# A change to a kernel

A Trainium2 kernel in raw Bass. Each change is traced through the code before it is run; then its result is given, and at the end why.

## The inputs

The reference program's inputs, by name, type and shape:

~~~text
x: float32 [4, 512, 256]
ctx_1024: float32 [4, 512, 256]
mask_Bx1x1xS2_if0: int32 [4, 1, 1, 512]
g_xattn: float32 [1]
g_ffn: float32 [1]
L0_xattn_wq: float32 [256, 256]
L0_xattn_bq: float32 [256]
L0_xattn_wk: float32 [256, 256]
L0_xattn_bk: float32 [256]
L0_xattn_wv: float32 [256, 256]
L0_xattn_bv: float32 [256]
L0_xattn_gqw: float32 [512, 1]
L0_xattn_gkw: float32 [512, 1]
L0_xattn_wo: float32 [256, 256]
L0_xattn_bo: float32 [256]
L0_ffn_Wq: float32 [256, 256]
L0_ffn_bq: float32 [256]
L0_ffn_Wk: float32 [256, 256]
L0_ffn_bk: float32 [256]
L0_ffn_Wv: float32 [256, 256]
L0_ffn_bv: float32 [256]
L0_ffn_Wo: float32 [256, 256]
L0_ffn_bo: float32 [256]
L0_ffn_router_w: float32 [256, 1]
L0_ffn_router_b: float32 [1]
L0_ffn_W1: float32 [4, 256, 1024]
L0_ffn_b1: float32 [4, 1024]
L0_ffn_W2: float32 [4, 1024, 256]
L0_ffn_b2: float32 [4, 256]
L0_ffn_ln1_g: float32 [256]
L0_ffn_ln1_b: float32 [256]
L0_ffn_ln2_g: float32 [256]
L0_ffn_ln2_b: float32 [256]
~~~

## The kernel

This version passes the check below. Parts that the changes do not touch are left out, as marked.

~~~python
import numpy as np
import concourse.bass as bass
from concourse import mybir
from contextlib import ExitStack
fp32 = mybir.dt.float32
fp32r = mybir.dt.float32r
int32 = mybir.dt.int32
uint32 = mybir.dt.uint32
ALU = mybir.AluOpType
ACT = mybir.ActivationFunctionType
AX = mybir.AxisListType
def gated_block_kernel(nc, x, ctx, g_xattn, g_ffn, wq, bq, wk, bk, wv, bv, gqw, gkw, wo, bo,
                       Wq, Bq, Wk, Bk, Wv, Bv, Wo, Bo, router_w, router_b, W1, b1, W2, b2,
                       ln1_g, ln1_b, ln2_g, ln2_b, out):
    B, S, D = x.shape
    H = 16
    DH = D // H
    E, _, F = W1.shape
    P = 128
    TT = S // P
    KD = D // P
    NT = B * TT
    NTOK = B * S
    NF = F // P
    EPS = 1e-5
    SCALE = DH ** -0.5
    G = 4
# ... lines 28 to 34 stand in the diff
    m_dram = nc.dram_tensor("m_dram", (2, 32, 4, 32), fp32, kind="Internal").ap()
    res_dram = nc.dram_tensor("res_dram", (NTOK, D), fp32, kind="Internal").ap()
    tok_dram = nc.dram_tensor("tok_dram", (NTOK, 2 * D), fp32, kind="Internal").ap()
    xf_dram, x1_dram = tok_dram[:, 0:D], tok_dram[:, D:2 * D]
    es = ExitStack()
    with es:
        def sb(name, shape, dt=fp32):
            return es.enter_context(nc.sbuf_tensor(name, shape, dt))
# ... lines 43 to 48 left out
        rows_bc = sb("rows_bc", [P, 9, D])
        BO, BO2, BV, G1, B1, RW, G2, B2, GRW = range(9)
        b1_col = sb("b1_col", [P, E * NF])
# ... lines 52 to 55 left out
        gsum = sb("gsum", [P, 4])
        bG = sb("bG", [P, 2 * KD])
        gqw_col, cols = columns[:, 0:TT], columns[:, TT:TT + 5 * KD].rearrange("p (i k) -> p i k", k=KD)
        ident = sb("ident", [P, P])
# ... lines 60 to 80 left out
        dots, means, rstds = sb("dots", [P, NT]), sb("means", [P, NT]), sb("rstds", [P, NT])
        keys = sb("keys", [P, NT])
        b2_bc = sb("b2_bc", [P, E, D])
        with ExitStack() as attention:
# ... lines 85 to 96 left out
            QS = att("QS", [P, H // 2, S], fp32r)
            KS = att("KS", [P, H // 2, S], fp32r)
# ... lines 99 to 104 left out
        xin, cin = xc[:, 0:TT, :], xc[:, TT:2 * TT, :]
        xT, cT = xcT[:, 0:KD, :], xcT[:, KD:2 * KD, :]
        oT = oC[:, 0:KD, :]
        W2_sb = [xc, xcT[:, :, :].rearrange("p k (h d) -> p (k h) d", d=D), oC[:, :, :].rearrange("p k (h d) -> p (k h) d", d=D), w_first]
        hid = t_a[:, :, :].rearrange("p t d -> p (t d)").rearrange("p (r f n) -> p r f n", r=2, f=2)
        W1_lo = sb("W1_lo", [P, E * KD, F], fp32r)
# ... lines 111 to 120 stand in the diff
        not_first = sb("not_first", [P, E, NT])
        least = sb("least", [P, E])
        thresholds = sb("thresholds", [P, NTOK // SLOT])
        lo_is, hi_is = sb("lo_is", [P, P]), sb("hi_is", [P, COLS])
        token_id = sb("token_id", [P, NT])
        slot_x = sb("slot_x", [P, SA, 2 * D])
# ... lines 127 to 133 stand in the diff
        ids, load_ids = sb("ids", [P, SA + COLS], int32), sb("load_ids", [P, COLS], int32)
        ids_now, load_next_ids = sb("ids_now", [P, SA], int32), sb("load_next_ids", [P, SA], int32)
        r_int, r_int2 = sb("r_int", [P, NT], int32), sb("r_int2", [P, NT], int32)
        r_f = sb("r_f", [P, NT])
        onehot, upto, place = sb("onehot", [P, E, NT]), sb("upto", [P, E, NT]), sb("place", [P, E, NT])
        n_over = sb("n_over", [P, E, NTOK // SLOT])
        n_slots, ends, base = sb("n_slots", [P, E]), sb("ends", [P, E]), sb("base", [P, E])
        ends_i = sb("ends_i", [P, E], int32)
# ... lines 142 to 144 left out
        amax = [psum(f"amax{i}", [P, 512]) for i in range(3)]
        sc, side = [[psum(f"{n}{i}", [P, 512]) for i in range(2)] for n in ("sc", "side")]
        pv = psum("pv", [P, 512])
        BANKS = side + sc + amax + [pv]
        OUT_BANKS = sc + side
        SEMS = {}
        def sems(names):
            return [SEMS.setdefault(n, sem(n)) for n in names.split()]
# ... lines 153 to 155 left out
        pool_ready, stack_ready, v1_ready, consts_ready, gates_ready = sems("pool_ready stack_ready v1_ready consts_ready gates_ready")
# ... lines 157 to 162 left out
        xT_done, cT_done, sT_done, hi_done, lo_done, v_done, max_done, mneg_done, mT_done = sems(
            "xT_done cT_done sT_done hi_done lo_done v_done max_done mneg_done mT_done")
        m_stored, x1_stored, res_stored, xf_stored, r_loaded = sems("m_stored x1_stored res_stored xf_stored r_loaded")
        m_loaded, qk_stored, stack_loaded = sems("m_loaded0 m_loaded1"), sems("qk_stored0 qk_stored1 qk_stored2 qk_stored3"), sems("stack0 stack1 stack2 stack3")
        sc_full, exp_done, pv_done, av_done, rec_done, an_done, aT_done = sems("sc_full exp_done pv_done av_done rec_done an_done aT_done")
        r_done, dot_done, xn_done, xfm_done, xf_done, keys_ready = sems("r_done dot_done xn_done xfm_done xf_done keys_ready")
        w2_loaded, route_step, onehot_done, counts_full, ends_ready, tok_id = sems(
            "w2_loaded route_step onehot_done counts_full ends_ready tok_id")
        x1_kept, x1_held, slot_ids, slot_free, xb_ready, slot_out, out_stored, slot_T, slot_xh, slot_xT_done = sems(
# ... lines 172 to 186 stand in the diff
            return (sc + side)[u % 4] if u >= WIDE else sc[u % 2]
        def maximum_of(m):
            return m // 16, m // 8 % 2, m // 2 % 4, 1 - m % 2
        def rows_of(c, n):
            return slice(64 * c, 64 * c + n)
        UNITS = 16 * G
# ... lines 193 to 216 left out
        EARLY = [(w, part) for w in (0, 1, 3) for part in range(2)]
        SPLITS = {202 + 4 * i: i for i in range(2 * 3)}
        SECOND_LAYERS = {144 + 10 * i: i for i in range(2 * E)}
        END = B * UNITS
# ... lines 221 to 229 left out
        def at(table, u):
# ... lines 231 to 359 left out
        def pool_program(pool):
# ... lines 361 to 401 left out
            def residual(b):
                pool.wait_ge(sT_full, b * 2 + 2)
                for t in range(TT):
                    nc.gpsimd.tensor_tensor(t_a[:, t, :], t_a[:, t, :], rows_bc[:, BO2, :], ALU.add).then_inc(res_done, 1)
                pool.wait_ge(res_done, b * TT + TT)
                pool.dma_start(token_rows(res_dram, b), t_a[:, :, :]).then_inc(res_stored, 16)
# ... lines 408 to 442 left out
            def split_early(w, part):
                n = (KD, NF)[w % 2] // 2
                whole, high, low = [t[:, part * n:(part + 1) * n, :] for t in expert_weights(w)]
                if (w, part) == EARLY[0][:2]:
                    pool.wait_ge(w_early, EARLY_LOADS * 16)
                    pool.wait_ge(pv_done, (B - 1) * 16)
                    for j in range(4):
                        pool.wait_ge(qk_stored[j], B * 16)
                nc.gpsimd.tensor_copy(high, whole).then_inc(early_split, 1)
# ... lines 452 to 468 stand in the diff
                pool.wait_ge(rec_done, b * G + g + 1)
                wait(pool, aT_done, b * 2 + g // 2)
                nc.gpsimd.tensor_tensor(an[:, :, g % 2, :], av_v[:, :, 0:DH], rec[:, :].unsqueeze(2).broadcast_to([P, S // 32, DH]), ALU.mult).then_inc(an_done, 1)
            for u in range(END + OVER):
                for b, what in at(GPSIMD, u):
                    if what[0] == "an":
# ... lines 475 to 482 left out
                        store_x1(b)
                    elif what == "residual":
                        residual(b)
                    elif what == "ln2":
                        ffn_scale(b)
                    elif what == "xf":
# ... lines 489 to 502 stand in the diff
            for v, first in ((gqw.rearrange("s o -> (s o)"), 0), (bq, 4), (bk, 6), (bv, 8), (Bq, 10), (Bk, 12)):
                n = v.shape[0] // P
                act.dma_start(column_rows[first:first + n, :], v.rearrange("(k p) -> k p", p=P)).then_inc(columns_loaded, 16)
            act.dma_start(w_sb["wv"][:, :, :], wv.rearrange("(k p) n -> p k n", p=P)).then_inc(wv_loaded, 16)
            act.wait_ge(columns_full, 1)
            nc.scalar.activation(columns[:, :], amax[2][:, 0:14], ACT.Identity).then_inc(columns_done, 1)
            def side_work(task, i, b):
                bank = BANKS[bank_of(task, i, b)]
# ... lines 511 to 556 left out
        def dve_program(dve):
# ... lines 558 to 726 left out
            for task, i in (("gv", 0), ("V", 0), ("Q", 0), ("V", 1), ("Q", 1)):
                side_work(task, i, 1)
            for m in range(16, AHEAD):
                row_maximum(m)
            side_work("Y", 0, 1)
# ... lines 732 to 745 stand in the diff
            tail_dve(dve)
        def pe_program(pe):
            last_use = [None] * len(BANKS)
            def transposes(bank, src, c, full, ready=None, b=0):
                for t in range(TT):
                    if ready is not None and c == 0:
                        pe.wait_ge(ready, t + 1 + b * TT)
                    last = nc.tensor.transpose(bank[:, t * P:(t + 1) * P], src[:, t, c * P:(c + 1) * P], ident[:, :])
                last.then_inc(full, 1)
            def features_out(bank, w, c, src, k, full):
                last = nc.tensor.matmul(bank[:, :], w[:, k, c * P:(c + 1) * P], src[:, k, :], start=(k == 0), stop=(k == KD - 1))
                if k == KD - 1:
                    last.then_inc(full, 1)
            def tokens_out(bank, w, j, src, tt, full):
                t = 2 * j + tt
                for k in range(KD):
                    last = nc.tensor.matmul(bank[:, tt * D:(tt + 1) * D], src[:, k, t * P:(t + 1) * P], w[:, k, :], start=(k == 0), stop=(k == KD - 1))
                if tt == 1:
                    last.then_inc(full, 1)
            def side_work(task, i, half, b):
                bank = BANKS[bank_of(task, i, b)]
# ... lines 767 to 776 left out
                elif task == "gv":
                    pe.wait_ge(xT_done, b * 2 + 2)
                    pe.wait_ge(csum_done, b * 2 + 2)
                    for a, (w, s) in enumerate((("wq", xsum), ("wk", csum))):
                        for c in range(KD):
                            for k in range(KD):
                                last = nc.tensor.matmul(bank[:, a * KD + c:a * KD + c + 1], w_sb[w][:, k, c * P:(c + 1) * P], s[:, k:k + 1], start=(k == 0), stop=(k == KD - 1))
# ... lines 784 to 821 left out
            def weighted_values(r):
# ... lines 823 to 828 left out
                for hh in range(HG):
                    pair, c = pair_of(g % G, hh)
                    last = nc.tensor.matmul(pv[32 * hh:32 * hh + 32, :], V1[b % 2][:, kc, 8 * c + pair, :],
# ... lines 832 to 873 left out
            for u in range(END + OVER):
                if u % 2 == 0:
                    for c in range(2):
                        if u + c < END:
                            score(u + c)
                        if u + c + AHEAD < END:
                            score_for_maxima(u + c + AHEAD)
                r = u - (PV_AFTER_WIDE if u >= WIDE else PV_AFTER)
                if r % 4 == 0 and 0 <= r < END:
                    weighted_values(r // 4)
                for b, (task, i, half) in at(BLOCKS, u):
# ... lines 885 to 890 stand in the diff
            for k in range(KD):
                pe.wait_ge(aT_done, (B - 1) * 2 + k + 1)
                for t in range(TT):
                    last = nc.tensor.matmul(OUT_BANKS[t][:, 0:D], aT[:, k, t * P:(t + 1) * P], w_sb["Wo"][:, k, :], start=(k == 0), stop=(k == KD - 1))
                    if k == KD - 1:
                        last.then_inc(last_O, 1)
                    if k == KD - 1 and t >= 1 and t + 1 < TT:
                        plus_residual(t + 1)
                if k == 0:
# ... lines 900 to 908 stand in the diff
                return [W1_sb[:, e * KD:(e + 1) * KD, :], W1_hi[e][:, :, :], W1_lo[:, e * KD:(e + 1) * KD, :]]
            return [W2_sb[e][:, :, :], W2_hi[e][:, :, :], W2_lo[:, e * NF:(e + 1) * NF, :]]
# ... lines 911 to 917 stand in the diff
        def split_weights(eng, ops, done, which):
            for w in which:
# ... lines 920 to 937 stand in the diff
                nc.gpsimd.tensor_tensor(rstd[0][:, 0:SA], var_eps[:, 0:SA], mhalf[:, 0:SA], ALU.pow).then_inc(slot_rstd, 1)
            def send(n):
                for a in range(SA):
                    pool.wait_ge(slot_out, n * SA + a + 2)
                    pool.sem_inc(pool_passed, 1)
                    nc.gpsimd.indirect_dma_start(out_rows, bass.IndirectOffsetOnAxis(ap=ids_now[:, a:a + 1], axis=0), slot_z[:, a, :], None,
                                                 bounds_check=NTOK - 1, oob_is_err=False).then_inc(out_stored, 16)
# ... lines 945 to 947 left out
            def next_out(n):
                sent(n)
                nc.gpsimd.tensor_copy(ids_now[:, :], ids[:, bass.ds(n * SA, SA)]).then_inc(slot_ids, 1)
                pool.wait_ge(slot_ids, n * 2 + 2)
                pool.sem_inc(pool_passed, 1)
            def keep_x1(n):
                nc.gpsimd.tensor_copy(slot_x1[:, :, :], next_x1[:, :, :]).then_inc(x1_kept, 1)
            def hold_x1(n):
# ... lines 956 to 963 stand in the diff
                        pool.sem_inc(pool_passed, 1)
                    hold_x1(i)
                    nc.gpsimd.tensor_copy(load_next_ids[:, :], load_ids[:, bass.ds(i * SA + SA, SA)]).then_inc(slot_ids, 1)
                    pool.wait_ge(slot_ids, i * 2 + 1)
                    pool.sem_inc(pool_passed, 1)
                    pool.wait_ge(x1_held, i + 1)
                    pool.sem_inc(pool_passed, 1)
# ... lines 971 to 977 left out
                    send(i)
            keep_x1(end)
            pool.sem_inc(slot_ids, 1)
            finish(end)
            next_out(end)
# ... lines 983 to 1014 stand in the diff
            dve.wait_ge(bn_done, B * 3 * TT)
            step = [0]
            def link(ins):
                step[0] += 1
                ins.then_inc(route_step, 1)
                dve.wait_ge(route_step, step[0])
            link(nc.vector.scalar_tensor_tensor(keys[:, :], means[:, :], gsum[:, 2:3], dots[:, :], ALU.mult, ALU.subtract))
# ... lines 1022 to 1026 left out
            dve.wait_ge(pool_ready, POOL_CONSTS + 2)
            link(nc.vector.tensor_tensor(r_f[:, :], r_int[:, :], keys[:, :], ALU.is_gt))
            link(nc.vector.tensor_tensor(r_int2[:, :], r_int[:, :], r_f[:, :], ALU.subtract))
            link(nc.vector.tensor_scalar(r_int[:, :], r_int2[:, :], E - 1, None, ALU.bitwise_and))
            nc.vector.tensor_tensor(onehot[:, :, :], r_int[:, :].unsqueeze(1).broadcast_to([P, E, NT]), expert_id[:, :].unsqueeze(2).broadcast_to([P, E, NT]), ALU.is_equal).then_inc(onehot_done, 1)
            for t in range(TT):
                nc.vector.scalar_tensor_tensor(t_r[:, t, :], OUT_BANKS[t][:, 0:D], mv[2][:, t, 0:1], rows_bc[:, G1, :], ALU.subtract, ALU.mult).then_inc(xg1_done, 1)
# ... lines 1034 to 1039 stand in the diff
            link(nc.vector.tensor_tensor_scan(ends[:, :], ones[:, 0:E], n_slots[:, :], 0.0, ALU.mult, ALU.add))
            nc.vector.tensor_copy(ends_i[:, :], ends[:, :]).then_inc(ends_ready, 1)
            nc.vector.tensor_tensor(place[:, :, :], upto[:, :, :], pv[:, 0:E * NT].rearrange("p (e t) -> p e t", e=E), ALU.add).then_inc(route_step, 1)
            step[0] += 1
            link(nc.vector.tensor_tensor(base[:, :], ends[:, :], n_slots[:, :], ALU.subtract))
            link(nc.vector.scalar_tensor_tensor(place[:, :, :], base[:, :].unsqueeze(2).broadcast_to([P, E, NT]), float(SLOT), place[:, :, :], ALU.mult, ALU.add))
            link(nc.vector.tensor_tensor(place[:, :, :], place[:, :, :], onehot[:, :, :], ALU.mult))
# ... lines 1047 to 1051 left out
            def low_hot(t):
                nc.vector.tensor_tensor(lo_hot[:, t:t + 4, :], lo_is[:, :].unsqueeze(1).broadcast_to([P, 4, P]), lo_i[:, t:t + 4].unsqueeze(2).broadcast_to([P, 4, P]), ALU.is_equal).then_inc(hot_done, 1)
            low_hot(0)
            dve.wait_ge(hot_done, 1)
            nc.vector.tensor_tensor(hi_hot[:, 1, :, :], hi_hot[:, 0, :, :].bitcast(fp32), token_id[:, :].unsqueeze(2).broadcast_to([P, NT, COLS]), ALU.mult).then_inc(hot_done, 1)
            for t in range(1, TT):
                low_hot(4 * t)
# ... lines 1059 to 1071 stand in the diff
                nc.vector.tensor_tensor(low, hid[:, q % 2, :, :], high.bitcast(fp32), ALU.subtract).then_inc(hid_split, 1)
            def residual(n):
                dve.wait_ge(xb_ready, n + 1)
                dve.wait_ge(slot_out, n * SA + 1)
                dve.wait_ge(y_full, n + 1)
                nc.vector.tensor_tensor(slot_y[:, 0, :], amax[0][:, 0:D], slot_xb[:, 0, :], ALU.add).then_inc(z_step, 1)
# ... lines 1078 to 1087 stand in the diff
                    nc.vector.bn_stats(stats[:, a, :], slot_y[:, a, :]).then_inc(z_step, 1)
                dve.wait_ge(z_step, n * 8 + 4)
                dve.sem_inc(dve_passed, 1)
                for a in range(SA):
                    nc.vector.bn_aggr(mv[0][:, a, :], stats[:, a, :]).then_inc(slot_mv, 1)
                dve.wait_ge(slot_mv, n * SA + SA)
                nc.vector.tensor_scalar(var_eps[:, 0:SA], mv[0][:, 0:SA, 1], EPS, None, ALU.add).then_inc(slot_ve, 1)
            def layernorm(n):
                dve.wait_ge(slot_rstd, n + 1)
                for a in range(SA):
                    nc.vector.tensor_scalar(slot_y[:, a, :], slot_y[:, a, :], mv[0][:, a, 0:1], rstd[0][:, a:a + 1], ALU.subtract, ALU.mult).then_inc(z_step, 1)
                for a in range(SA):
                    dve.wait_ge(z_step, n * 8 + 5 + a)
                    nc.vector.tensor_tensor(slot_y[:, a, :], slot_y[:, a, :], rows_bc[:, G2, :], ALU.mult).then_inc(z_step, 1)
                    if a == 0:
                        dve.wait_ge(x1_kept, n + 1)
# ... lines 1104 to 1165 stand in the diff
                for k, (xp, wp) in steps:
                    w = (W1_hi[e][:, k, f * P:(f + 1) * P], W1_lo[:, e * KD + k, f * P:(f + 1) * P])[wp]
                    last = nc.tensor.matmul(hid_bank[f % 4], w, slot_xT[:, xp, k, :], start=((k, (xp, wp)) == steps[0]), stop=((k, (xp, wp)) == steps[-1]))
                last.then_inc(hid_full, 1)
            def down(e, i, f):
                pe.wait_ge(hid_split, i * (NF // 2) + f // 2 + 3)
                if f == 0:
                    pe.wait_ge(y_free, i + 1)
                for a in range(SA):
                    for xp, wp in PARTS:
                        w = (W2_hi[e][:, f, :], W2_lo[:, e * NF + f, :])[wp]
# ... lines 1177 to 1194 stand in the diff
            for a in range(SA):
                pe.wait_ge(slot_xa[a], end * 16 + 16)
        block = es.enter_context(nc.Block())
        @block.sync
        def _(sp):
            sp_program(sp)
        @block.gpsimd
        def _(pool):
            pool_program(pool)
        @block.scalar
        def _(act):
            act_program(act)
        @block.vector
        def _(dve):
            dve_program(dve)
        @block.tensor
        def _(pe):
# ... lines 1212 to 1231 left out
~~~

## The check

Each version is built for the chip and then run in the instruction-level simulator with its race detector on. The run must end, and the outputs must be finite and agree with the reference within bounds. A version can fail by a data race, a semaphore race, a deadlock, NaN or inf, wrong values, a read of memory that it has not written, or a refusal by the build. The simulator fills memory that was never written with NaN and refuses most reads of bytes that still belong to an earlier tile.

## Change 1, to the kernel above

~~~diff
--- before.py
+++ after.py
@@ -28,7 +28,9 @@
     HG = H // G
     SLOT = 256
     SA = SLOT // P
-    MAXS = NTOK // SLOT + E
+    MAXS = NTOK // SLOT + E + 1
+    FIRST = (B - 1) * TT
+    FIRST_BASE = -2 * NTOK
     COLS = (MAXS + 1) * SA
     PAD = 2 * NTOK
     qk_dram = nc.dram_tensor("qk_dram", (4, 2, P, S), fp32, kind="Internal").ap()
@@ -111,10 +113,11 @@
         W2_lo = sb("W2_lo", [P, E * NF, D], fp32r)
         W1_hi = [sb(f"W1_hi{e}", [P, KD, F], fp32r) for e in range(1, E)]
         hid_hi, hid_lo = sb("hid_hi", [P, NF, SLOT], fp32r), sb("hid_lo", [P, NF, SLOT], fp32r)
-        lo_hot = hid_hi[:, :, :].rearrange("p f n -> p (f n)").rearrange("p (t n) -> p t n", n=P)
+        first_lo_hot = hid_lo[:, 0:FIRST * P // SLOT, :].rearrange("p f n -> p (f n)").rearrange("p (t n) -> p t n", n=P)
         W1_hi.insert(0, sb("W1_hi0", [P, KD, F], fp32r))
         slot_xT = sb("slot_xT", [P, 2, KD, SLOT], fp32r)
         W2_hi = [sb(f"W2_hi{e}", [P, NF, D], fp32r) for e in range(E)]
+        lo_hot = W2_hi[E - 1][:, :, :].rearrange("p f n -> p (f n)").rearrange("p (t n) -> p t n", n=P)
         before = sb("before", [P, P])
         ones = sb("ones", [P, P])
         expert_id = sb("expert_id", [P, E])
@@ -127,7 +130,14 @@
         slot_z = sb("slot_z", [P, SA, D])
         slot_xb = sb("slot_xb", [P, SA, D])
         slot_y = sb("slot_y", [P, SA, D])
-        no_rows = sb("no_rows", [P, SA])
+        no_rows = sb("no_rows", [P, 2 * SA])
+        first_small = slot_z[:, :, :].rearrange("p a d -> p (a d)")
+        def first_row(i, n=FIRST):
+            return first_small[:, FIRST * i:FIRST * i + n]
+        first_keys, first_f, first_onehot, first_upto, first_place, first_pos, first_hi = [first_row(i) for i in range(7)]
+        first_int, first_int2, first_pos_i, first_lo = [first_row(i).bitcast(int32) for i in range(7, 11)]
+        first_hi_hot, first_id_hot = [r.rearrange("p (t n) -> p t n", n=SA) for r in (first_row(11, SA * FIRST), slot_xT[:, 1, 0, 0:SA * FIRST])]
+        first_hi_is, first_fill, first_ids = first_row(16, SA), first_row(17, 1), first_row(18, SA).bitcast(int32)
         slot_x1, next_x1 = sb("slot_x1", [P, SA, D]), sb("next_x1", [P, SA, D])
         hi_hot = sb("hi_hot", [P, 2, NT, COLS], fp32r)
         hi_f = sb("hi_f", [P, NT])
@@ -172,15 +182,16 @@
             "x1_kept x1_held slot_ids slot_free xb_ready slot_out out_stored slot_T slot_xh slot_xT_done")
         slot_xa = sems("slot_xa0 slot_xa1")
         hot_done, ids_full, ids_ready = sems("hot_done ids_full ids_ready")
-        hid_full, hid_done, hid_split, slot_mv, slot_ve, slot_rstd, z_step, y_full, y_free, w_high, w_split_dve, last_O, xr_done, w_early, xg1_done, x1b_done, early_split, xf_last, ids0_ready = sems(
-            "hid_full hid_done hid_split slot_mv slot_ve slot_rstd z_step y_full y_free w_high w_split_dve last_O xr_done w_early xg1_done x1b_done early_split xf_last ids0_ready")
+        hid_full, hid_done, hid_split, slot_mv, slot_ve, slot_rstd, z_step, y_full, y_free, w_high, w_split_dve, last_O, xr_done, w_early, xg1_done, x1b_done, early_split, xf_last, first_step, first_done, first_counts, first_hot, first_full, first_ready = sems(
+            "hid_full hid_done hid_split slot_mv slot_ve slot_rstd z_step y_full y_free w_high w_split_dve last_O xr_done w_early xg1_done x1b_done early_split xf_last first_step first_done first_counts first_hot first_full first_ready")
         av_v = av[:, :].rearrange("p (n d) -> p n d", d=32)
         pool_passed, dve_passed = sems("pool_passed dve_passed")
         W_LOADS2 = 3 + 16
         EARLY_CONSTS, CONSTS = 6, 11
         POOL_CONSTS = 7
         EARLY_LOADS, W2_LOADS = KD + 2 * 2, (E - 1) * KD + 2 * (E - 2) + 2
-        TOK_CONSTS = 6
+        TOK_CONSTS = 7
+        ROUTE_FIRST = 232
         def pair_of(g, hh):
             return 2 * g + hh // 2, hh % 2
         def score_bank(u):
@@ -452,17 +463,17 @@
                 pool.wait_ge(early_split, 2 * EARLY.index((w, part)) + 1)
                 nc.gpsimd.tensor_tensor(low, whole, high.bitcast(fp32), ALU.subtract).then_inc(early_split, 1)
             def routing_constants():
-                pool.wait_ge(sc_full, END)
-                for t, pattern, base_id, per_row in ((thresholds, [[SLOT, NTOK // SLOT]], 0, 0), (lo_is, [[1, P]], 0, 0),
-                                                     (hi_is, [[P, COLS]], 0, 0), (token_id, [[P, NT]], -PAD, 1), (expert_id, [[1, E]], 0, 0)):
-                    nc.gpsimd.iota(t[:, :], pattern, base=base_id, channel_multiplier=per_row, allow_small_or_imprecise_dtypes=True).then_inc(tok_id, 1)
+                pool.wait_ge(sc_full, (B - 1) * UNITS + UNITS // 2)
+                for t, pattern, base_id, per_row in ((first_hi_is, [[P, SA]], FIRST_BASE, 0), (thresholds[:, :], [[SLOT, NTOK // SLOT]], 0, 0), (lo_is[:, :], [[1, P]], 0, 0),
+                                                     (hi_is[:, :], [[P, COLS]], 0, 0), (token_id[:, :], [[P, NT]], -PAD, 1), (expert_id[:, :], [[1, E]], 0, 0)):
+                    nc.gpsimd.iota(t, pattern, base=base_id, channel_multiplier=per_row, allow_small_or_imprecise_dtypes=True).then_inc(tok_id, 1)
                 nc.gpsimd.memset(ones[:, :], 1.0).then_inc(pool_ready, 1)
                 nc.gpsimd.memset(before[:, :], 0.0).then_inc(pool_ready, 1)
                 nc.gpsimd.memset(not_first[:, :, :], 1.0).then_inc(pool_ready, 1)
                 nc.gpsimd.memset(least[:, :], 1.0).then_inc(pool_ready, 1)
                 pool.wait_ge(pool_ready, POOL_CONSTS)
                 nc.gpsimd.memset(not_first[:, :, 0], 0.0).then_inc(pool_ready, 1)
-                nc.gpsimd.memset(least[:, 0:1], 2.0).then_inc(pool_ready, 1)
+                nc.gpsimd.memset(least[:, 0:1], 3.0).then_inc(pool_ready, 1)
                 nc.gpsimd.affine_select(out=before[:, :], in_=before[:, :], compare_op=ALU.is_gt, fill=-1.0,
                                         base=0, pattern=[[1, P]], channel_multiplier=-1).then_inc(tok_id, 1)
             def normalised(b, g):
@@ -489,14 +500,20 @@
                         ffn_input(b)
                 if u in SPLITS:
                     split_early(*EARLY[SPLITS[u]])
-            routing_constants()
+                if u == ROUTE_FIRST - 5:
+                    routing_constants()
+                if u == ROUTE_FIRST + 11:
+                    pool.wait_ge(x1_stored, B * 16)
+                    pool.wait_ge(xf_stored, (B - 1) * 16)
+                    pool.wait_ge(first_ready, 1)
+                    load_rows(slot_x, tok_dram[0:(B - 1) * S, :], first_ids, slot_xa)
+            pool.wait_ge(sc_full, END)
             pool.wait_ge(pv_done, B * 16)
-            pool.wait_ge(x1_stored, B * 16)
+            for a in range(2 * SA):
+                pool.dma_start(no_rows[:, a:a + 1], router_b.partition_broadcast(P)).then_inc(out_stored, 16)
             for a in range(SA):
-                pool.dma_start(no_rows[:, a:a + 1], router_b.partition_broadcast(P)).then_inc(out_stored, 16)
-            nc.gpsimd.iota(ids[:, 0:SA], [[0, SA]], base=PAD, channel_multiplier=0).then_inc(ids0_ready, 1)
-            nc.gpsimd.memset(slot_z[:, :, :], 0.0).then_inc(ids0_ready, 1)
-            nc.gpsimd.memset(next_x1[:, :, :], 0.0).then_inc(ids0_ready, 1)
+                pool.wait_ge(slot_xa[a], 16)
+            nc.gpsimd.tensor_copy(next_x1[:, :, :], slot_x[:, :, D:2 * D]).then_inc(x1_held, 1)
             ffn_scale(B - 1)
             tail_pool(pool)
         def act_program(act):
@@ -732,14 +749,26 @@
             for u in range(END + OVER):
                 if u + AHEAD < END:
                     row_maximum(u + AHEAD)
+                if u == ROUTE_FIRST:
+                    first_expert(dve)
+                elif u == ROUTE_FIRST + 2:
+                    first_places(dve)
+                elif u == ROUTE_FIRST + 8:
+                    first_rows(dve)
                 for b, tasks in at(VECTOR, u):
                     for task, i in tasks:
                         side_work(task, i, b)
             dve.wait_ge(mv_done[1], B * TT)
+            dve.sem_inc(hid_split, 2)
+            dve.sem_inc(xb_ready, 1)
             for t in range(TT):
                 dve.wait_ge(last_O, t + 1)
                 bn[0] += 1
                 nc.vector.bn_stats(stats[:, t, :], OUT_BANKS[t][:, 0:D]).then_inc(bn_done, 1)
+                if t == 1:
+                    x_low(dve, 0)
+                if t == 2:
+                    add_bias(dve, 0, 0)
             side_work("r", TT, B - 1)
             for t in range(TT):
                 side_work("dot", t, B - 1)
@@ -885,6 +914,10 @@
                     side_work(task, i, half, b)
                 if u in (0, 2):
                     fill(BANKS[7], 1)
+                if u == ROUTE_FIRST + 2:
+                    count_first(pe)
+                elif u == ROUTE_FIRST + 6:
+                    place_first(pe)
             def plus_residual(t):
                 nc.tensor.matmul(OUT_BANKS[t][:, 0:D], ident[:, :], t_r[:, t, :], start=False, stop=False)
             pe.wait_ge(exp_done, END)
@@ -900,9 +933,14 @@
                     pe.wait_ge(r_loaded, B * 16)
                     plus_residual(0)
                     plus_residual(1)
+                    transpose_x(pe, 0)
             tail_pe(pe)
         hid_bank = [bank[:, 0:SLOT] for bank in (sc[0], sc[1], amax[2], side[1])]
         PARTS = ((0, 0), (1, 0), (0, 1))
+        def first_hid_bank(f):
+            return amax[1 + f // 2 % 2][:, f % 2 * SLOT:(f % 2 + 1) * SLOT]
+        def x_bank(n):
+            return amax[2] if isinstance(n, int) and n == 0 else side[0]
         def expert_weights(w):
             e = w // 2
             if w % 2 == 0:
@@ -911,7 +949,7 @@
         def expert_slots(eng):
             first = 0
             for e in range(E):
-                end = eng.value_load(ends_i[0:1, e:e + 1], min_val=e + 2, max_val=MAXS - (E - 1 - e))
+                end = eng.value_load(ends_i[0:1, e:e + 1], min_val=e + 3, max_val=MAXS - (E - 1 - e))
                 yield e, first, end
                 first = end
         LATE = (2, 4, 5, 6, 7)
@@ -920,18 +958,20 @@
                 whole, high, low = expert_weights(w)
                 eng.wait_ge(w_high, LATE.index(w) + 1)
                 ops.tensor_tensor(low, whole, high.bitcast(fp32), ALU.subtract).then_inc(done, 1)
+        def load_rows(to, dram, at, s):
+            for a in range(SA):
+                nc.gpsimd.indirect_dma_start(to[:, a, :], None, dram, bass.IndirectOffsetOnAxis(ap=at[:, a:a + 1], axis=0)).then_inc(s[a], 16)
         def tail_pool(pool):
-            def load_rows(to, dram, at, s):
-                for a in range(SA):
-                    nc.gpsimd.indirect_dma_start(to[:, a, :], None, dram, bass.IndirectOffsetOnAxis(ap=at[:, a:a + 1], axis=0)).then_inc(s[a], 16)
             for t in range(TT):
                 pool.wait_ge(xr_done, t + 1)
                 nc.gpsimd.tensor_tensor(t_r[:, t, :], t_r[:, t, :], rows_bc[:, B1, :], ALU.add).then_inc(xf_done, 1)
             pool.wait_ge(xf_stored, (B - 1) * 16)
             pool.wait_ge(xf_last, 32)
             pool.wait_ge(ids_ready, 2)
-            load_rows(slot_x, tok_dram, load_ids, slot_xa)
-            pool.wait_ge(ids0_ready, 3)
+            pool.wait_ge(x1_held, 1)
+            pool.wait_ge(xb_ready, 2)
+            pool.wait_ge(slot_T, 1)
+            load_rows(slot_x, tok_dram, load_ids[:, SA:2 * SA], slot_xa)
             def finish(n):
                 pool.wait_ge(slot_ve, n + 1)
                 pool.sem_inc(pool_passed, 1)
@@ -956,8 +996,13 @@
                 pool.wait_ge(x1_kept, n + 1)
                 pool.sem_inc(pool_passed, 1)
                 nc.gpsimd.tensor_copy(next_x1[:, :, :], slot_x[:, :, D:2 * D]).then_inc(x1_held, 1)
+            pool.wait_ge(out_stored, 2 * SA * 16)
+            pool.sem_inc(slot_free, 1)
+            pool.sem_inc(x1_kept, 1)
+            pool.sem_inc(slot_ids, 2)
+            pool.sem_inc(slot_rstd, 1)
             for e, first, end in expert_slots(pool):
-                with pool.Fori(first, end) as i:
+                with pool.Fori(1 if e == 0 else first, end) as i:
                     keep_x1(i)
                     for a in range(SA):
                         pool.wait_ge(slot_xa[a], i * 16 + 16)
@@ -983,32 +1028,88 @@
             send(end)
             sent(end + 1)
         def tail_act(act):
+            act.wait_ge(res_stored, B * 16)
+            act.sem_inc(hid_done, 4)
+            def x_high(n):
+                act.wait_ge(slot_T, n + 1)
+                nc.scalar.activation(slot_xT[:, 0, :, :].rearrange("p k n -> p (k n)"), (x_bank(n))[:, :], ACT.Identity).then_inc(slot_xh, 1)
+            def weights_high(which):
+                for w in which:
+                    whole, high, low = expert_weights(w)
+                    nc.scalar.activation(high, whole, ACT.Identity).then_inc(w_high, 1)
+            def rectify(e, i, f, bank):
+                q = f // 2
+                act.wait_ge(hid_split, i * (NF // 2) + q + 1)
+                bias = b1_col[:, e * NF + f:e * NF + f + 1]
+                nc.scalar.activation(hid[:, q % 2, f % 2, :], bank, ACT.Relu, bias=bias)
+                nc.scalar.activation(hid_hi[:, f, :], bank, ACT.Relu, bias=bias).then_inc(hid_done, 1)
+            def rectify_first(q):
+                act.wait_ge(hid_full, 2 * q + 2)
+                for f in (2 * q, 2 * q + 1):
+                    rectify(0, 0, f, first_hid_bank(f))
             act.wait_ge(w2_loaded, W2_LOADS * 16)
             act.wait_ge(pv_done, B * 16)
-            for w in LATE:
-                whole, high, low = expert_weights(w)
-                nc.scalar.activation(high, whole, ACT.Identity).then_inc(w_high, 1)
+            weights_high(LATE[0:1])
+            x_high(0)
+            weights_high(LATE[1:2])
+            rectify_first(0)
+            rectify_first(1)
             act.wait_ge(keys_ready, B)
             for t in range(TT):
                 act.wait_ge(xg1_done, t + 1)
                 nc.scalar.activation(t_r[:, t, :], t_r[:, t, :], ACT.Identity, scale=rstds[:, (B - 1) * TT + t:(B - 1) * TT + t + 1]).then_inc(xr_done, 1)
-            act.wait_ge(res_stored, B * 16)
+            weights_high(LATE[2:4])
+            rectify_first(2)
+            rectify_first(3)
+            act.wait_ge(ids_full, 1)
+            weights_high(LATE[4:5])
             act.wait_ge(ends_ready, 1)
-            act.sem_inc(hid_done, 4)
-            def x_high(n):
-                act.wait_ge(slot_T, n + 1)
-                nc.scalar.activation(slot_xT[:, 0, :, :].rearrange("p k n -> p (k n)"), side[0][:, :], ACT.Identity).then_inc(slot_xh, 1)
-            x_high(0)
+            x_high(1)
             for e, first, end in expert_slots(act):
-                with act.Fori(first, end) as i:
+                with act.Fori(1 if e == 0 else first, end) as i:
                     for f in range(NF):
-                        q = f // 2
                         act.wait_ge(hid_full, i * NF + f + 1)
-                        act.wait_ge(hid_split, i * (NF // 2) + q + 1)
-                        bias = b1_col[:, e * NF + f:e * NF + f + 1]
-                        nc.scalar.activation(hid[:, q % 2, f % 2, :], hid_bank[f % 4], ACT.Relu, bias=bias)
-                        nc.scalar.activation(hid_hi[:, f, :], hid_bank[f % 4], ACT.Relu, bias=bias).then_inc(hid_done, 1)
+                        rectify(e, i, f, hid_bank[f % 4])
                     x_high(i + 1)
+        def x_low(dve, n):
+            dve.wait_ge(slot_xh, n + 1)
+            nc.vector.tensor_tensor(slot_xT[:, 1, :, :].rearrange("p k n -> p (k n)"), x_bank(n)[:, :], slot_xT[:, 0, :, :].bitcast(fp32).rearrange("p k n -> p (k n)"), ALU.subtract).then_inc(slot_xT_done, 1)
+        def add_bias(dve, e, n):
+            for a in range(SA):
+                dve.wait_ge(slot_xa[a], n * 16 + 16)
+            nc.vector.tensor_tensor(slot_xb[:, :, :], slot_x[:, :, 0:D], b2_bc[:, e:e + 1, :].broadcast_to([P, SA, D]), ALU.add).then_inc(xb_ready, 1)
+        def first_link(dve, ins, value):
+            ins.then_inc(first_step, 1)
+            dve.wait_ge(first_step, value)
+        def first_expert(dve):
+            dve.wait_ge(keys_ready, B - 1)
+            dve.wait_ge(dot_done, (B - 1) * (TT + 1))
+            dve.wait_ge(tok_id, TOK_CONSTS)
+            dve.wait_ge(pool_ready, POOL_CONSTS + 2)
+            first_link(dve, nc.vector.scalar_tensor_tensor(first_keys, means[:, 0:FIRST], gsum[:, 2:3], dots[:, 0:FIRST], ALU.mult, ALU.subtract), 1)
+            first_link(dve, nc.vector.scalar_tensor_tensor(first_keys, first_keys, -1.0, rstds[:, 0:FIRST], ALU.mult, ALU.mult), 2)
+            nc.vector.tensor_scalar(first_int, first_keys, gsum[:, 3:4], None, ALU.add).then_inc(first_step, 1)
+            first_link(dve, nc.vector.tensor_scalar(first_keys, first_keys, gsum[:, 3:4], None, ALU.add), 4)
+            first_link(dve, nc.vector.tensor_tensor(first_f, first_int, first_keys, ALU.is_gt), 5)
+            first_link(dve, nc.vector.tensor_tensor(first_int2, first_int, first_f, ALU.subtract), 6)
+            first_link(dve, nc.vector.tensor_scalar(first_int, first_int2, E - 1, None, ALU.bitwise_and), 7)
+            nc.vector.tensor_tensor(first_onehot, first_int, expert_id[:, 0:1].broadcast_to([P, FIRST]), ALU.is_equal).then_inc(first_done, 1)
+        def first_places(dve):
+            dve.wait_ge(first_counts, 1)
+            first_link(dve, nc.vector.tensor_tensor_scan(first_upto, ones[:, 0:FIRST], amax[0][:, FIRST:2 * FIRST], 0.0, ALU.mult, ALU.add), 8)
+            first_link(dve, nc.vector.tensor_tensor(first_place, first_upto, amax[0][:, 0:FIRST], ALU.add), 9)
+            first_link(dve, nc.vector.scalar_tensor_tensor(first_pos, first_place, float(FIRST_BASE), first_onehot, ALU.add, ALU.mult), 10)
+            first_link(dve, nc.vector.tensor_copy(first_pos_i, first_pos), 11)
+            first_link(dve, nc.vector.tensor_scalar(first_lo, first_pos_i, P - 1, None, ALU.bitwise_and), 12)
+            nc.vector.tensor_tensor(first_lo_hot, lo_is[:, :].unsqueeze(1).broadcast_to([P, FIRST, P]), first_lo.unsqueeze(2).broadcast_to([P, FIRST, P]), ALU.is_equal).then_inc(first_hot, 1)
+            first_link(dve, nc.vector.tensor_tensor(first_hi, first_pos, first_lo, ALU.subtract), 13)
+            first_link(dve, nc.vector.tensor_tensor(first_hi_hot, first_hi_is.unsqueeze(1).broadcast_to([P, FIRST, SA]), first_hi.unsqueeze(2).broadcast_to([P, FIRST, SA]), ALU.is_equal), 14)
+            nc.vector.tensor_tensor(first_id_hot, first_hi_hot, token_id[:, 0:FIRST].unsqueeze(2).broadcast_to([P, FIRST, SA]), ALU.mult).then_inc(first_hot, 1)
+            first_link(dve, nc.vector.tensor_scalar(first_fill, first_upto[:, FIRST - 1:FIRST], -1.0, float(SLOT), ALU.mult, ALU.add), 15)
+            first_link(dve, nc.vector.tensor_scalar(first_fill, first_fill, 0.0, None, ALU.max), 16)
+        def first_rows(dve):
+            dve.wait_ge(first_full, 1)
+            nc.vector.tensor_scalar(first_ids, amax[1][:, 0:SA], float(PAD), float((B - 1) * S - 1), ALU.add, ALU.min).then_inc(first_ready, 1)
         def tail_dve(dve):
             dve.wait_ge(keys_ready, B)
             dve.wait_ge(dot_done, B * (TT + 1))
@@ -1034,6 +1135,7 @@
             dve.wait_ge(counts_full, 1)
             count = pv[:, E * NT:2 * E * NT].rearrange("p (e t) -> p e t", e=E)
             link(nc.vector.tensor_tensor_scan(upto[:, :, :].rearrange("p e t -> p (e t)"), not_first[:, :, :].rearrange("p e t -> p (e t)"), pv[:, E * NT:2 * E * NT], 0.0, ALU.mult, ALU.add))
+            link(nc.vector.tensor_scalar(upto[:, 0, FIRST:NT], upto[:, 0, FIRST:NT], first_fill, None, ALU.add))
             link(nc.vector.tensor_tensor(n_over[:, :, :], thresholds[:, :].unsqueeze(1).broadcast_to([P, E, NTOK // SLOT]), upto[:, :, NT - 1:NT].broadcast_to([P, E, NTOK // SLOT]), ALU.is_lt))
             link(nc.vector.reduce_sum(n_slots[:, :], n_over[:, :, :], AX.X))
             link(nc.vector.tensor_tensor(n_slots[:, :], n_slots[:, :], least[:, :], ALU.max))
@@ -1059,13 +1161,6 @@
             dve.wait_ge(ids_full, 1)
             nc.vector.tensor_scalar(load_ids[:, :], pv[:, 0:COLS], float(PAD), float(NTOK - 1), ALU.add, ALU.min).then_inc(ids_ready, 1)
             nc.vector.tensor_scalar(ids[:, SA:SA + COLS], pv[:, 0:COLS], float(PAD), None, ALU.add).then_inc(ids_ready, 1)
-            dve.wait_ge(slot_xa[0], 16)
-            split_weights(dve, nc.vector, w_split_dve, (2,))
-            dve.wait_ge(w2_loaded, W2_LOADS * 16)
-            dve.sem_inc(hid_split, 2)
-            def x_low(n):
-                dve.wait_ge(slot_xh, n + 1)
-                nc.vector.tensor_tensor(slot_xT[:, 1, :, :].rearrange("p k n -> p (k n)"), side[0][:, :], slot_xT[:, 0, :, :].bitcast(fp32).rearrange("p k n -> p (k n)"), ALU.subtract).then_inc(slot_xT_done, 1)
             def split_hidden(i, q):
                 dve.wait_ge(hid_done, i * NF + 2 * q + 2 + 4)
                 high, low = [h[:, 2 * q:2 * q + 2, :] for h in (hid_hi, hid_lo)]
@@ -1078,10 +1173,6 @@
                 nc.vector.tensor_tensor(slot_y[:, 1, :], amax[1][:, 0:D], slot_xb[:, 1, :], ALU.add).then_inc(y_free, 1)
                 dve.wait_ge(y_free, n + 1)
                 dve.sem_inc(z_step, 1)
-            def add_bias(e, n):
-                for a in range(SA):
-                    dve.wait_ge(slot_xa[a], n * 16 + 16)
-                nc.vector.tensor_tensor(slot_xb[:, :, :], slot_x[:, :, 0:D], b2_bc[:, e:e + 1, :].broadcast_to([P, SA, D]), ALU.add).then_inc(xb_ready, 1)
             def slot_stats(n):
                 for a in range(SA):
                     dve.wait_ge(z_step, n * 8 + 2)
@@ -1104,62 +1195,88 @@
                         dve.wait_ge(slot_free, n + 1)
                     dve.wait_ge(z_step, n * 8 + 7 + a)
                     nc.vector.tensor_tensor(slot_z[:, a, :], slot_y[:, a, :], slot_x1[:, a, :], ALU.add).then_inc(slot_out, 1)
-            dve.sem_inc(xb_ready, 1)
-            add_bias(0, 0)
-            x_low(0)
             for done, n in ((slot_out, 1 + SA), (y_free, 1), (z_step, 8), (slot_mv, SA), (slot_ve, 1)):
                 dve.sem_inc(done, n)
+            split_hidden(0, 0)
+            split_hidden(0, 1)
+            dve.wait_ge(w2_loaded, W2_LOADS * 16)
+            split_weights(dve, nc.vector, w_split_dve, (2,))
+            split_hidden(0, 2)
+            split_hidden(0, 3)
+            split_weights(dve, nc.vector, w_split_dve, (4,))
+            x_low(dve, 1)
             for e, first, end in expert_slots(dve):
                 if e == 0:
-                    first = 1
-                    split_weights(dve, nc.vector, w_split_dve, (4,))
-                    split_hidden(0, 0)
+                    residual(1)
+                    add_bias(dve, 0, 1)
+                    split_hidden(1, 0)
+                    slot_stats(1)
                     split_weights(dve, nc.vector, w_split_dve, (5,))
-                    split_hidden(0, 1)
-                    split_hidden(0, 2)
+                    split_hidden(1, 1)
+                    split_hidden(1, 2)
                     split_weights(dve, nc.vector, w_split_dve, (6,))
-                    split_hidden(0, 3)
-                    x_low(1)
+                    layernorm(1)
+                    split_hidden(1, 3)
+                    x_low(dve, 2)
                     split_weights(dve, nc.vector, w_split_dve, (7,))
-                    dve.wait_ge(slot_rstd, 1)
-                with dve.Fori(first, end) as i:
+                with dve.Fori(2 if e == 0 else first, end) as i:
                     residual(i)
-                    add_bias(e, i)
+                    add_bias(dve, e, i)
                     split_hidden(i, 0)
                     slot_stats(i)
                     split_hidden(i, 1)
                     split_hidden(i, 2)
                     layernorm(i)
                     split_hidden(i, 3)
-                    x_low(i + 1)
+                    x_low(dve, i + 1)
             residual(end)
             slot_stats(end)
             layernorm(end)
+        def transpose_x(pe, n):
+            for a in range(SA):
+                pe.wait_ge(slot_xa[a], n * 16 + 16)
+                for k in range(KD):
+                    last = nc.tensor.transpose(x_bank(n)[:, k * SLOT + a * P:k * SLOT + (a + 1) * P], slot_x[:, a, k * P:(k + 1) * P], ident[:, :])
+            last.then_inc(slot_T, 1)
+        def count_first(pe):
+            pe.wait_ge(max_done, END)
+            pe.wait_ge(tok_id, TOK_CONSTS)
+            pe.wait_ge(first_done, 1)
+            nc.tensor.matmul(amax[0][:, 0:FIRST], before[:, :], first_onehot, start=True, stop=True)
+            nc.tensor.matmul(amax[0][:, FIRST:2 * FIRST], ones[:, :], first_onehot, start=True, stop=True).then_inc(first_counts, 1)
+        def place_first(pe):
+            pe.wait_ge(first_hot, 2)
+            for t in range(FIRST):
+                last = nc.tensor.matmul(amax[1][:, 0:SA], first_lo_hot[:, t, :], first_id_hot[:, t, :], start=(t == 0), stop=(t == FIRST - 1))
+            last.then_inc(first_full, 1)
         def tail_pe(pe):
-            def keep_busy(n):
-                for _ in range(n):
-                    nc.tensor.matmul(amax[0][:, :], ident[:, :], rows_bc[:, G2:G2 + 2, :].rearrange("p o d -> p (o d)"), start=True, stop=True)
-            keep_busy(4)
-            pe.wait_ge(tok_id, TOK_CONSTS)
+            def up_first(q):
+                if q >= 2:
+                    pe.wait_ge(hid_done, 4 + 2 * (q - 2) + 2)
+                for f in (2 * q, 2 * q + 1):
+                    steps = [(k, part) for k in range(KD) for part in PARTS]
+                    for k, (xp, wp) in steps:
+                        w = (W1_hi[0][:, k, f * P:(f + 1) * P], W1_lo[:, k, f * P:(f + 1) * P])[wp]
+                        last = nc.tensor.matmul(first_hid_bank(f), w, slot_xT[:, xp, k, :], start=((k, (xp, wp)) == steps[0]), stop=((k, (xp, wp)) == steps[-1]))
+                    last.then_inc(hid_full, 1)
+            pe.wait_ge(early_split, 2 * len(EARLY))
+            pe.wait_ge(slot_xT_done, 1)
+            up_first(0)
+            up_first(1)
             pe.wait_ge(onehot_done, 1)
             oh = onehot[:, :, :].rearrange("p e t -> p (e t)")
             nc.tensor.matmul(pv[:, 0:E * NT], before[:, :], oh, start=True, stop=True)
             nc.tensor.matmul(pv[:, E * NT:2 * E * NT], ones[:, :], oh, start=True, stop=True).then_inc(counts_full, 1)
-            keep_busy(7)
+            up_first(2)
             for t in range(NT):
                 if t % 4 == 0:
                     pe.wait_ge(hot_done, (3, 4, 5, 6)[t // 4])
                 last = nc.tensor.matmul(pv[:, 0:COLS], lo_hot[:, t, :], hi_hot[:, 1, t, :], start=(t == 0), stop=(t == NT - 1))
             last.then_inc(ids_full, 1)
+            up_first(3)
             pe.wait_ge(w2_loaded, W2_LOADS * 16)
             pe.wait_ge(ends_ready, 1)
             pe.sem_inc(y_full, 1)
-            def transpose_x(n):
-                for a in range(SA):
-                    pe.wait_ge(slot_xa[a], n * 16 + 16)
-                    for k in range(KD):
-                        last = nc.tensor.transpose(side[0][:, k * SLOT + a * P:k * SLOT + (a + 1) * P], slot_x[:, a, k * P:(k + 1) * P], ident[:, :])
-                last.then_inc(slot_T, 1)
             def up(e, i, f):
                 pe.wait_ge(hid_done, i * NF + f + 1)
                 steps = [(k, part) for k in range(KD) for part in PARTS]
@@ -1177,18 +1294,22 @@
                         last = nc.tensor.matmul(amax[a][:, 0:D], (hid_hi, hid_lo)[xp][:, f, a * P:(a + 1) * P], w, start=(f == 0 and (xp, wp) == PARTS[0]), stop=(f == NF - 1 and (xp, wp) == PARTS[-1]))
                 if f == NF - 1:
                     last.then_inc(y_full, 1)
-            keep_busy(4)
-            transpose_x(0)
+            pe.wait_ge(hid_done, 4 + 6)
+            for f in range(NF - 2):
+                down(0, 0, f)
+            transpose_x(pe, 1)
+            for f in range(NF - 2, NF):
+                down(0, 0, f)
             for e, first, end in expert_slots(pe):
                 wait(pe, early_split, 2 * len(EARLY))
                 wait(pe, w_split_dve, (0, 1, 3, 5)[e])
-                with pe.Fori(first, end) as i:
+                with pe.Fori(1 if e == 0 else first, end) as i:
                     pe.wait_ge(slot_xT_done, i + 1)
                     for f in range(NF):
                         up(e, i, f)
                         if f >= 4:
                             down(e, i, f - 4)
-                    transpose_x(i + 1)
+                    transpose_x(pe, i + 1)
                     for f in range(NF - 4, NF):
                         down(e, i, f)
             pe.wait_ge(slot_free, end + 2)
~~~

### Trace

1. Hunks in order.
 - Sizes: MAXS gains one; FIRST and FIRST_BASE are new.
 - `lo_hot` moves from hid_hi to W2_hi[E-1]. `first_lo_hot` views hid_lo, and the small `first_*` views lie in slot_z and slot_xT.
 - Semaphores `first_*` replace ids0_ready; TOK_CONSTS becomes 7.
 - Routing constants move into the loop at u=227, and an early load into slot_x comes at u=243.
 - DVE and PE gain first_expert, first_places, first_rows, count_first and place_first, on amax[0] and amax[1].
 - Slot 0 leaves the dynamic loops: amax[2] for its transpose, amax[1] and amax[2] for up_first. Counters are preset by `sem_inc`.
 - keep_busy and the slot -1 dummy go.

2. Shapes. `(3, 4, 5, 6)[t // 4]` gives NT=16; TT=4, so B=4 and FIRST=12. SLOT=256 and SA=2; the loops over q give NF=8. With D=256, slot_z holds 512 words per partition. first_row(18) ends at 12*18+2=218, and first_row(11, 24) ends at 156, below row 16 at 192. first_lo_hot takes 6*256=1536=12*128 words. lo_hot takes 16*128=2048=8*256. All fit. COLS goes from 26 to 28, which is a small growth.

3. Does lo_hot collide with expert 3's weights? W2_hi[3] is w=7, LATE[4], written by `weights_high(LATE[4:5])` after `act.wait_ge(ids_full, 1)`. PE raises ids_full with the last lo_hot matmul. EARLY writes only w=0, 1, 3. No collision.

4. Does the early slot hold the same tokens as final slot 0? `before` yields minus the count at rows ≥ m, so place is an exclusive rank. first_pos is rank-4096 for expert 0 and otherwise 0. `& 127` of a negative multiple of 128 plus rank gives rank&127. first_hi then equals -4096 or -3968 for ranks below 256, which is first_hi_is; a 0 matches neither. In the full routing, tokens of tiles 12..15 receive first_fill=max(0, 256-count), so with 100 early tokens later ones start at rank 256. Slot 0 is the same in both. Empty rows are clamped on load to 1535, and on store their id PAD=4096 exceeds bounds_check.

5. Is MAXS=13 enough? With no expert-0 token, upto is 256, one slot, raised to 3 by `least`. The other three experts share 2048 tokens in at most 10 slots, so the sum is 13. The min_val e+3 agrees with 3 plus one per expert.

6. Constants and steps. tok_id gets six iotas and one affine_select, 7 in all. pool_ready reaches 9. first_step: 1, 2, an unwaited 3, then 4 to 7 in first_expert; 8 to 16 in first_places. Each dependent read follows the wait for its producer; first_id_hot and first_lo_hot raise first_hot to 2 before PE reads them. One DVE input comes from PSUM in each scan and add, the other from SBUF. Legal.

7. amax banks. count_first waits `max_done, END`, so the maxima have left. DVE reads amax[0] before it raises first_hot, and reads amax[1] before slot_xT_done. up_first(0) writes amax[1] after slot_xT_done, and up_first(1) writes amax[2] after x_low has read it. The two halves of a bank are opened one after the other, so the second start bit interrupts no open sum; the Trainium skill on PSUM says it clears bits, not data. up_first(2) waits hid_done 6, which is 4+2; up_first(3) waits 8.

8. Suspicion: does up(0, 1, 2) write amax[2], with hid_done≥11, while ACT still reads f=7 there? Before that, down(0,0,6) waits hid_split 6, which is split_hidden(0,3), and that waits hid_done 12. All eight reads are finished by then. The wait in up alone would not have been enough, but the earlier one is.

9. Slot 1 reload of slot_x. Pool waits `x1_held, 1`, `xb_ready, 2` and `slot_T, 1`: the copy, the bias add and the transposes have all read slot 0. They also passed their slot_xa≥16 waits, so the second DMA's increments cannot meet those. The next value is 32=1*16+16.

10. Presets.
 - slot_ids 2, then 3 and 4 against i*2+1 and i*2+2.
 - x1_kept 1, then keep_x1(1) makes 2, as hold_x1(1) wants.
 - slot_rstd 1, and layernorm(1) wants 2.
 - out_stored: four no_rows DMAs give 64, in place of two plus the dummy send.
 - slot_out 3, and residual(1) wants 3.
 - y_full 1 plus slot 0's down gives 2. z_step 8, then residual brings 10, wanted as 8+2.
 - DVE peels slot 1 and loops from 2; the other engines loop from 1. ids[:, 0:SA] is unwritten, but the first next_out in the loop takes n=1.

11. A cycle of waits? DVE at t=1 waits slot_xh, ACT waits slot_T and w2_loaded, and PE's transpose needs slot_x loaded at u=243. The SP program is left out; W2 buffers wait on attention readers as far as printed. Next: rectify_first(2) needs hid_split 3 from split_hidden(0,0), which follows ids_full; PE reaches ids_full with hid_done 6, not beyond rectify_first(1). x_low(1) needs x_high(1), ends_ready and transpose_x(1), which needs hid_split 5 from split_hidden(0,2), issued earlier on DVE. No cycle.

12. Overlay with attention buffers. Tensors made after the attention stack reuse its bytes. Constants and slot_z are now written after sc_full 224 rather than END, and hid_lo and slot_xT are reached through tok_id, behind pool's waits for pv_done 48 and qk_stored. The offsets of QS and KS depend on left-out lines, as does bank_of for late tasks on amax. The positions of x1_stored and keys_ready in the pool schedule are not printed either. None of these shows a fault. The threshold 224 is exactly half the last batch, as a layout with KS halves would need.

13. Early `dve.sem_inc(hid_split, 2)` frees hid, a view of t_a. ACT's `act.wait_ge(res_stored, B * 16)` covers the residual store out of t_a. Whether a late DVE task scribbles there is unprinted.

14. Weighing: counters, banks, aliases and slot arithmetic agree wherever they are visible. The riskiest new access is the early write into slot_z and slot_x over attention memory, ordered by `pool.wait_ge(sc_full, (B - 1) * UNITS + UNITS // 2)`. If something fails, a data race there or on amax comes first. The forecast is a pass.

Verdict before the run: it passes the check (chance of passing: 66 in 100).

### Result

The version passed the check. It also gave the right result on a Trainium2 chip.

## Why change 1 passed

A near version deadlocked:

~~~text
DeadlockException: Deadlock detected!
simulate(): machine quiescent with 42 timeline(s) still parked — deadlock:
  core 0 I-2095: parked on SemWait { wait: SyncWait { sync_type: semaphore, id: 203, ant_name: Some("slot_T"), wait_mode: sem_ge_imm, wait_value: Some(2), wait_reg: None }, receive_overhead_ns: 8 }
  core 0 I-3700: parked on SemWait { wait: SyncWait { sync_type: semaphore, id: 204, ant_name: Some("slot_xh"), wait_mode: sem_ge_imm, wait_value: Some(2), wait_reg: None }, receive_overhead_ns: 7 }
[cut]
~~~

From that version to this one:

~~~diff
--- before.py
+++ after.py
@@ -1196,4 +1196,6 @@
                     dve.wait_ge(z_step, n * 8 + 7 + a)
                     nc.vector.tensor_tensor(slot_z[:, a, :], slot_y[:, a, :], slot_x1[:, a, :], ALU.add).then_inc(slot_out, 1)
+            for done, n in ((slot_out, 1 + SA), (y_free, 1), (z_step, 8), (slot_mv, SA), (slot_ve, 1)):
+                dve.sem_inc(done, n)
             split_hidden(0, 0)
             split_hidden(0, 1)
@@ -1204,6 +1206,4 @@
             split_weights(dve, nc.vector, w_split_dve, (4,))
             x_low(dve, 1)
-            for done, n in ((slot_out, 1 + SA), (y_free, 1), (z_step, 8), (slot_mv, SA), (slot_ve, 1)):
-                dve.sem_inc(done, n)
             for e, first, end in expert_slots(dve):
                 if e == 0:
~~~

The easiest place to break is the peeled slot 0, where PE runs six `down(0, 0, f)` calls before `transpose_x(pe, 1)`. `down` holds `if f == 0: pe.wait_ge(y_free, i + 1)`, so slot 0 needs y_free 1. Before `residual(1)`, only the DVE preset loop with `(y_free, 1)` and `dve.sem_inc(done, n)` raises it. In the passing version that loop precedes `split_hidden(0, 0)`, so no wait on slot 1 stands in front of it.

The near version put the loop after `x_low(dve, 1)`. Then `x_low` waits slot_xh 2, which `x_high(1)` raises after slot_T 2, which PE raises in `transpose_x(pe, 1)`. PE reaches that only past y_free 1, and DVE would give it only after `x_low`. The message prints two links: I-3700 on slot_xh at 2 and I-2095 on slot_T at 2. The list is cut, so PE's own wait is not shown, but the code leaves y_free: with DVE at `x_low(dve, 1)` and ACT at `x_high(1)`, hid_split has reached 6 and hid_done 12, and the second slot_x load needs none of the moved presets.

The rule comes from the code: an increment issued behind a wait on the same queue cannot serve that wait. Bank reuse in `down` is closed separately by `pe.wait_ge(hid_done, 4 + 6)`: ACT has then read f=4 and f=5 out of amax[1].

The trace in hindsight. The forecast was right. Steps 8 to 11 decided it, and their counts recompute: hid_done 11 against 12, hid_split 5 and 6, slot_ids 3 and 4, z_step 10. Step 11 has a gap: for `transpose_x(1)` it names hid_split 5 but not y_free 1, and step 10 leaves y_free out of the presets, so "No cycle" was closed without the link that deadlocked the near version. Steps 12 and 13 rested on left-out lines for the attention layout, `bank_of` and t_a. Step 10's claim on the first `next_out` also leans on unprinted lines. The clean run finds no race or unwritten read there.

To carry over. When one loop trip is peeled and counters are preset by `sem_inc`, follow each preset to its first waiter on another engine, and check that nothing queued before the preset waits, through any chain, on what that waiter does next.
